# A change to a kernel

A Trainium2 kernel in Tile for eight cores. Each change is traced through the code before it is run; then its result is given, and at the end why.

## The reference

~~~python
import numpy as np
import jax
import jax.numpy as jnp
def _softmax(x, axis=-1):
    return jax.nn.softmax(x, axis=axis)
def _gelu(x):
    return jax.nn.gelu(x, approximate=True)
def _silu(x):
    return jax.nn.silu(x)
def _sigmoid(x):
    return jax.nn.sigmoid(x)
def _layernorm(x, axis=-1, eps=1e-5):
    m = jnp.mean(x, axis=axis, keepdims=True)
    v = jnp.var(x, axis=axis, keepdims=True)
    return (x - m) / jnp.sqrt(v + eps)
def _scatter_add(tgt, idx, src, axis=0):
    return tgt.at[idx].add(src)
def _segment_sum(src, seg, n):
    return jax.ops.segment_sum(src, seg, n)
kernel_name = 'mk_adj_preln_d1_adj_512_4799a3'
def setup_float32(seed: int = 0):
    np.random.seed(seed)
    _w = jnp.asarray
    def _rec_inputs():
        import jax
        import jax.numpy as jnp
        _gk = jax.random.key(0)
        x = -0.0002928 + 1 * jax.random.normal(jax.random.fold_in(_gk, 1), (8192, 512), jnp.float32)
        _a = jax.random.bernoulli(jax.random.fold_in(_gk, 2), 0.000488281, (8192, 8192))
        _a = jnp.logical_or(_a, jnp.swapaxes(_a, -1, -2))
        _a = jnp.logical_or(_a, jnp.eye(8192, dtype=bool))
        _af = _a.astype(jnp.float32)
        _af = _af * jax.random.uniform(jax.random.fold_in(_gk, 3), (8192, 8192), jnp.float32, 0.05, 5.41998)
        adj = _af
        return x, adj
    x, adj = _rec_inputs()
    def _L0_gnn_setup():
        import jax, jax.numpy as jnp
        import numpy as np
        N = 8192
        D = 512
        EPS = 1e-12
        key = jax.random.key(0)
        k1, k2 = jax.random.split(key)
        cur = jax.random.normal(k1, (N, D), dtype=jnp.float32)
        incidence_m = jax.random.normal(k2, (N, N), dtype=jnp.float32)
        return {'cur': cur, 'incidence_m': incidence_m}
    _L0_gnn_all = _L0_gnn_setup()
    _L0_gnn_in = {k: v for k, v in _L0_gnn_all.items() if k in ()}
    del _L0_gnn_all
    return {
        "x": x,
        "adj": adj,
    }
def reference_float32(x, adj):
    import jax
    import jax.numpy as jnp
    def _L0_gnn_ref(cur, incidence_m):
        import jax, jax.numpy as jnp
        import numpy as np
        N = 8192
        D = 512
        EPS = 1e-12
        mask = incidence_m > 0
        head = jax.lax.stop_gradient(mask.astype(incidence_m.dtype))
        head = head / jnp.maximum(jnp.sqrt(jnp.sum(head * head, axis=-1, keepdims=True)), EPS)
        inc = incidence_m + head
        edge_fea = inc @ cur
        edge_degree = jnp.sum(inc, axis=-1, keepdims=True)
        return edge_fea / edge_degree
    h = jnp.maximum(_layernorm(x, axis=-1), 0.0)
    x = x + _L0_gnn_ref(h, adj)
    return x
_drawn_inputs = setup_float32
def setup_float32(seed=0):
    import zlib
    import numpy as np
    out = dict(_drawn_inputs(seed))
    spreads = {}
    factors = {}
    for name, (base, spread) in spreads.items():
        noise = np.random.default_rng([zlib.crc32(name.encode()), seed]).standard_normal(out[name].shape)
        drawn = base * np.exp(spread * noise) if base else spread * noise
        out[name] = jnp.asarray(drawn.astype(out[name].dtype))
    for name, factor in factors.items():
        out[name] = (out[name] * factor).astype(out[name].dtype)
    return out
def setup_inputs():
    return {k: jnp.asarray(v).astype(jnp.bfloat16) for k, v in setup_float32(0).items()}
def reference(**inputs):
    out = reference_float32(**{k: v.astype(jnp.float32) for k, v in inputs.items()})
    return jax.tree.map(lambda v: v.astype(jnp.bfloat16), out)
~~~

## The kernel

This version passes the check below.

~~~python
import itertools
import concourse.bass as bass
from concourse import mybir
AF = mybir.ActivationFunctionType
ALU = mybir.AluOpType
BF = mybir.dt.bfloat16
F16 = mybir.dt.float16
F32 = mybir.dt.float32
U32 = mybir.dt.uint32
ET = mybir.EngineType
GROUPS = [list(range(8))]
NB = 8
NX = 6
def input_shard_spec():
    return {
        "x": (("core_a", "core_b", "hbm"), None),
        "adj": (("core_a", "core_b", "hbm"), None),
    }
def kernel(tc, ins, outs):
    nc = tc.nc
    x, adj, out = ins["x"], ins["adj"], outs[0]
    adj_v = adj[:, :].rearrange("(i c t) (r q f) -> t q c i r f", i=4, c=32, t=8, r=8, q=4)
    out_v = out[:, :].rearrange("(r p t) d -> t p r d", r=8, p=128, t=8)
    x_v = x[:, :].rearrange("(p t) d -> p t d", p=128, t=8)
    with (
        tc.sbuf_pool(name="one", bufs=1) as one,
        tc.sbuf_pool(name="work", bufs=2) as wk,
        tc.psum_pool(name="ps", bufs=4) as pp,
    ):
        nc.scalar.preload_act_table_set("sqrt_and_others")
        xs = one.tile([128, 8, 512], BF, name="xs")
        A, S, SQ, RP, DEG, AT, PS = {}, {}, {}, {}, {}, {}, {}
        tiny = one.tile([128, 1], F32, name="tiny")
        nc.vector.memset(tiny[:], -1.1754944e-38)
        epsc = one.tile([128, 1], F32, name="epsc")
        nc.vector.memset(epsc[:], 1e-5)
        half = one.tile([128, 1], F32, name="half")
        nc.vector.memset(half[:], 4096.0)
        mark = one.tile([128, 1], F32, name="mark")
        Bq = one.tile([128, 128], BF, name="Bq")
        nc.gpsimd.memset(Bq[:], 1.0)
        for q in range(4):
            v = Bq[32 * q:32 * q + 32, :].rearrange("p (b i) -> p b i", b=4)
            nc.gpsimd.affine_select(out=v, in_=v, compare_op=ALU.is_equal, fill=0.0, base=0,
                                    pattern=[[0, 4], [-1, 32]], channel_multiplier=1)
        sel = one.tile([128, 2, 4], F32, name="sel")
        nc.vector.memset(sel[:], 0.0)
        for q in range(4):
            nc.vector.memset(sel[32 * q:32 * q + 32, :, q:q + 1], 1.0)
        Ht = [one.tile([128, 8, 512], BF, name=f"H{t}") for t in range(8)]
        def load(b, eng):
            if b not in A:
                A[b] = wk.tile([128, 4, 8, 256], BF, name="a", bufs=3)
            for i in range(4):
                for q in range(4):
                    eng.dma_start(out=A[b][32 * q:32 * q + 32, i], in_=adj_v[b, q, :, i])
        def flat(b, i):
            return A[b][:, i].rearrange("p r f -> p (r f)")
        def junk():
            return wk.tile([128, 2048], BF, name="junk", bufs=1)
        def sign(b, i, cnt):
            nc.scalar.activation(junk()[:], flat(b, i), AF.Sign, bias=tiny[:], accum_out=cnt[:, i:i + 1])
        def dve_count(b, i, cnt):
            j = wk.tile([128, 2048], BF, name="hd", bufs=3)
            nc.vector.tensor_scalar(out=j[:], in0=flat(b, i), scalar1=0.0, scalar2=0.0, op0=ALU.is_gt, op1=ALU.add,
                                    accum_out=cnt[:, i:i + 1])
            nc.vector.tensor_scalar(out=cnt[:, i:i + 1], in0=cnt[:, i:i + 1], scalar1=2.0, scalar2=-2048.0,
                                    op0=ALU.mult, op1=ALU.add)
        def count_mm(b, ch, i0=0, i1=4):
            pc = pp.tile([128, 4], F32, name="pc", bufs=2)
            nc.tensor.matmul(pc[:, i0:i1], Bq[:], ch[:, i0:i1], start=True, stop=True)
            if i0 == 0:
                SQ[b] = wk.tile([128, 4], F32, name="sq", bufs=3)
            nc.scalar.activation(SQ[b][:, i0:i1], pc[:, i0:i1], AF.Sqrt, bias=half[:], scale=0.5)
        def recip_s(b, i0=0, i1=4):
            if i0 == 0:
                S[b] = wk.tile([128, 4], F32, name="s", bufs=3)
            nc.vector.tensor_scalar(out=S[b][:, i0:i1], in0=SQ[b][:, i0:i1], scalar1=1e-12, scalar2=None, op0=ALU.max)
            nc.vector.reciprocal(S[b][:, i0:i1], S[b][:, i0:i1])
        def asum(b, i):
            if i == 0:
                RP[b] = wk.tile([128, 4], F32, name="rp", bufs=3)
            nc.scalar.activation(junk()[:], flat(b, i), AF.Copy, accum_out=RP[b][:, i:i + 1])
        HD = {}
        def part(b, i0, i1, m):
            return A[b][:, i0:i1].rearrange("p i r (c m e) -> p (i r) m c e", m=4, e=2)[:, :, m]
        def p_head(b, m, i0=0, i1=4):
            if (b, m) not in HD:
                HD[b, m] = wk.tile([128, 4, 8, 64], BF, name="hd", bufs=3)
            for i in range(i0, i1):
                nc.vector.tensor_scalar(out=HD[b, m][:, i].rearrange("p r (c e) -> p r c e", e=2), in0=part(b, i, i + 1, m), scalar1=0.0,
                                        scalar2=S[b][:, i:i + 1], op0=ALU.is_gt, op1=ALU.mult)
        def p_add(b, m, i0=0, i1=4):
            hd = HD[b, m][:, i0:i1].rearrange("p i r (c e) -> p (i r) c e", e=2)
            nc.vector.tensor_tensor(out=hd, in0=part(b, i0, i1, m), in1=hd, op=ALU.add)
        def p_tr(b, m, i0=0, i1=4):
            if (b, m) not in AT:
                AT[b, m] = wk.tile([128, 8, 128], U32, name="AT", bufs=9)
            nc.vector.transpose(out=AT[b, m][:].rearrange("p r (i c) -> p i r c", i=4)[:, i0:i1],
                                in_=HD[b, m][:, i0:i1].bitcast(U32))
        def mm(b, m, e, r, d0=0, d1=512):
            if b == 0:
                ps = PS.setdefault((0, 0), None) or pp.tile([128, 512], F32, name="ps", bufs=4)
                PS[0, 0] = ps
                ps = ps[:, d0:d1]
            else:
                if (b, d0) not in PS:
                    PS[b, d0] = pp.tile([128, 512], F32, name="ps", bufs=4)
                ps = PS[b, d0][:, :d1 - d0]
            w = AT[b, m][:, r, :].bitcast(BF).rearrange("p (i e) -> p i e", e=2)
            nc.tensor.matmul(ps, w[:, :, e], Ht[2 * m + e][:, r, d0:d1],
                             start=(m + e + r == 0 and (b > 0 or d0 == 0)), stop=(m == 3 and e == 1 and r == 7))
        def deg_prep(b):
            hl2 = wk.tile([128, 2, 4], BF, name="hl2")
            nc.vector.tensor_copy(out=hl2[:, 0, :], in_=RP[b][:])
            nc.vector.tensor_tensor(out=hl2[:, 1, :], in0=RP[b][:], in1=hl2[:, 0, :], op=ALU.subtract)
            return hl2
        def deg_mm(b, hl2):
            pd = pp.tile([128, 8], F32, name="pd", bufs=2)
            nc.tensor.matmul(pd[:], Bq[:], hl2[:].rearrange("p a b -> p (a b)"), start=True, stop=True)
            return pd[:].rearrange("p (a b) -> p a b", a=2)
        def deg_fin(b, pd):
            dj = wk.tile([128, 2, 4], F32, name="dj")
            d1 = wk.tile([128, 1], F32, name="d1")
            deg = wk.tile([128, 1], F32, name="deg")
            nc.vector.tensor_tensor_reduce(out=dj[:, 0, :], in0=SQ[b][:], in1=sel[:, 0, :],
                                           scale=1.0, scalar=0.0, op0=ALU.mult, op1=ALU.add, accum_out=d1[:])
            nc.vector.tensor_tensor_reduce(out=dj[:], in0=pd, in1=sel[:],
                                           scale=1.0, scalar=d1[:], op0=ALU.mult, op1=ALU.add, accum_out=deg[:])
            nc.vector.reciprocal(deg[:], deg[:])
            DEG[b] = deg
        def finish_mul(b, d0, d1):
            n = d1 - d0
            o = wk.tile([128, n], BF, name=f"o{n}")
            nc.vector.scalar_tensor_tensor(out=o[:], in0=PS[b, d0][:, :n], scalar=DEG[b][:], in1=xs[:, b, d0:d1],
                                           op0=ALU.mult, op1=ALU.add)
            return o
        def fin(b):
            o = finish_mul(b, 0, 512)
            recv = wk.tile([128, 8, 512], BF, name="recv")
            with tc.collective(replica_groups=GROUPS, sems=1, shared_outs=[recv[:]]) as cc:
                inc = cc.remote_dma_broadcast_einops(recv[:], o[:], remote_sem=cc.sems[0],
                                                     repeat="R p f -> S p R f")
                cc.wait_inc(cc.sems[0], inc, acquire=[recv[:]])
            (nc.sync if b >= 6 else nc.gpsimd).dma_start(out=out_v[b], in_=recv[:])
        with tc.manual_schedule(engines={ET.PE, ET.DVE, ET.Activation, ET.SP}):
            for m in range(0, NX, 2):
                nc.sync.dma_start(out=xs[:, m:m + 2, :], in_=x_v[:, m:m + 2, :])
            load(0, nc.sync)
            load(1, nc.sync)
            st = one.tile([128, 8, 6], F32, name="st")
            mv = one.tile([128, 8, 2], F32, name="mv")
            rstd = one.tile([128, 8], F32, name="rstd")
            nmr = one.tile([128, 8], F32, name="nmr")
            A[2] = wk.tile([128, 4, 8, 256], BF, name="a", bufs=3)
            a2 = A[2][:].rearrange("p i r f -> p (i r f)")
            hx = wk.tile([128, 6, 512], BF, name="recv")
            hl = ([hx[:, 0, :]] + [a2[:, 4096 * t + 1792:4096 * t + 2304] for t in range(2)]
                  + [hx[:, t, :] for t in range(1, 6)])
            ev, seq = [], itertools.count()
            def at(t, f, *args):
                ev.append((t, next(seq), f, args))
            def run(until=1e9):
                todo = sorted((v for v in ev if v[0] < until), key=lambda v: v[:2])
                ev[:] = [v for v in ev if v[0] >= until]
                for _, _, f, args in todo:
                    f(*args)
            CNT, HL2 = {}, {}
            def warm(n):
                PS[1, 0] = pp.tile([128, 512], F32, name="ps", bufs=4)
                for _ in range(n):
                    nc.tensor.matmul(PS[1, 0][:], Bq[:], xs[:, 0, :], start=True, stop=True)
            def do_sign(b, i, on_dve=False):
                if i == 0:
                    CNT[b] = wk.tile([128, 4], F16, name="cnt", bufs=3)
                with nc.allow_low_precision(reason="a count up to 2048 is exact in fp16"):
                    (dve_count if on_dve else sign)(b, i, CNT[b])
            def do_cmm(b, i0=0, i1=4):
                count_mm(b, CNT.pop(b), i0, i1)
            def do_deg_prep(b):
                HL2[b] = deg_prep(b)
            def do_deg(b):
                deg_fin(b, deg_mm(b, HL2.pop(b)))
            def piece(t, b, m):
                at(t, p_head, b, m)
                at(t + 2.2, p_add, b, m)
                at(t + 4.6, p_tr, b, m)
            def piece_now(t, b, m):
                at(t, p_head, b, m)
                at(t + 0.001, p_add, b, m)
                at(t + 0.002, p_tr, b, m)
            def ln_stats(lo, hi):
                for t in range(lo, hi):
                    nc.vector.bn_stats(out=st[:, t, :], in_=xs[:, t, :])
                for t in range(lo, hi):
                    nc.vector.bn_aggr(out=mv[:, t, :], in_=st[:, t, :])
            def ln_sqrt(lo, hi):
                nc.scalar.activation(rstd[:, lo:hi], mv[:, lo:hi, 1], AF.Sqrt, bias=epsc[:])
            def ln_recip(lo, hi):
                r = rstd[:, lo:hi]
                nc.vector.reciprocal(r, r)
                nc.vector.scalar_tensor_tensor(out=nmr[:, lo:hi], in0=mv[:, lo:hi, 0], scalar=-1.0, in1=r,
                                               op0=ALU.mult, op1=ALU.mult)
            def load_rest():
                nc.vector.memset(xs[:, NX:, 0:1], 0.0)
                nc.sync.dma_start(out=xs[:, NX:, :], in_=x_v[:, NX:, :])
            ln_stats(0, NX)
            do_sign(0, 0)
            ln_sqrt(0, NX)
            do_sign(0, 1, True)
            ln_recip(0, NX)
            for t in range(2):
                nc.vector.tensor_scalar(out=hl[t], in0=xs[:, t, :], scalar1=mv[:, t, 0:1],
                                        scalar2=rstd[:, t:t + 1], op0=ALU.subtract, op1=ALU.mult)
            for k, (m, b) in enumerate(((1, 1), (2, 0), (2, 1), (3, 0), (3, 1))):
                piece_now(35 + 3.6 * k, b, m)
            def mms(t, b, m, e):
                for r in range(8):
                    at(t + 0.263 * r, mm, b, m, e, r)
            for m in range(4):
                for b in range(2):
                    for e in range(2):
                        if m + b == 0:
                            for d0 in (0, 256):
                                for r in range(8):
                                    at(29 + 2.1 * e + d0 / 256 + 0.1 * r, mm, b, m, e, r, d0, d0 + 256)
                        else:
                            bb, ee = (b, e) if m < 3 else (e, b)
                            mms(29.8 + 8.4 * m + 4.2 * b + 2.1 * e, bb, m, ee)
            with tc.collective(replica_groups=GROUPS, sems=10, shared_outs=[h[:] for h in Ht]) as cc:
                used = []
                def bcast(t, d0, d1):
                    sem = cc.sems[len(used)]
                    used.append(sem)
                    dst = Ht[t][:, :, d0:d1]
                    inc = cc.remote_dma_broadcast_einops(dst, hl[t][:, d0:d1], remote_sem=sem,
                                                         repeat="R p f -> S p R f")
                    cc.wait_inc(sem, inc, acquire=[dst])
                def send(t):
                    if t < 2:
                        nc.vector.tensor_scalar(out=hl[t], in0=hl[t], scalar1=0.0, scalar2=None, op0=ALU.max)
                        bcast(t, 0, 256)
                        bcast(t, 256, 512)
                    else:
                        nc.scalar.activation(hl[t], xs[:, t, :], AF.Relu, bias=nmr[:, t:t + 1],
                                             scale=rstd[:, t:t + 1])
                        bcast(t, 0, 512)
                at(19, do_sign, 0, 2)
                at(20.5, do_sign, 0, 3, True)
                at(21.4, do_cmm, 0)
                at(21.7, warm, 18)
                at(22.2, recip_s, 0)
                for i in range(3):
                    at((21.9, 24, 26)[i], do_sign, 1, i)
                at(22.3, p_head, 0, 0)
                at(23.4, p_add, 0, 0)
                at(24.5, send, 0)
                at(24.6, send, 1)
                at(25, p_tr, 0, 0)
                at(26.6, do_sign, 1, 3, True)
                at(27.8, p_head, 0, 1)
                at(27.9, do_cmm, 1)
                at(28.7, recip_s, 1)
                at(29.1, p_head, 1, 0)
                at(29.4, p_add, 1, 0)
                at(29.5, p_tr, 1, 0)
                at(29.6, p_add, 0, 1)
                at(29.7, p_tr, 0, 1)
                for t in range(2, 6):
                    at(29.2, send, t)
                for i in range(4):
                    at(34 + 2 * i, asum, 0, i)
                at(25.05, load_rest)
                at(38.5, ln_stats, NX, 8)
                at(40.9, asum, 1, 0)
                at(41, ln_sqrt, NX, 8)
                at(41.1, ln_recip, NX, 8)
                at(45, send, 6)
                for i in range(1, 3):
                    at(43.2 + 2 * i, asum, 1, i)
                at(47.4, do_sign, 2, 0)
                at(49, send, 7)
                at(36.5, load, 2, nc.sync)
                run(49.05)
            at(50, do_sign, 2, 1)
            at(51.5, asum, 1, 3)
            at(53, do_sign, 2, 2)
            at(54, do_sign, 2, 3, True)
            for i in range(4):
                at(58.2 + 2 * i, do_sign, 3, i)
            at(50, load, 3, nc.sync)
            at(57.9, do_cmm, 2)
            at(57.95, recip_s, 2)
            for b in range(2):
                at(51 + b, do_deg_prep, b)
                at(60 + 0.2 * b, do_deg, b)
            LAST = ((0, 256), (256, 384), (384, 448), (448, 512))
            def T(b):
                return 62.9 + 16.8 * (b - 2)
            for b in range(2, NB):
                for m in range(4):
                    (piece_now if b == 2 and m == 0 else piece)({2: 58 + 3.6 * m, 3: T(b) - 9.5 + 4 * m}.get(b, T(b) - 12 + 4.2 * m), b, m)
                    for e in range(2):
                        if b < NB - 1:
                            mms(T(b) + 4.2 * m + 2.1 * e, b, m, e)
                        else:
                            for d0, d1 in LAST:
                                for r in range(8):
                                    at(T(b) + 16.8 * d0 / 512 + (d1 - d0) / 512 * (4.2 * m + 2.1 * e + 0.26 * r),
                                       mm, b, m, e, r, d0, d1)
                for i in range(4):
                    at((T(b) + (4 if b == 2 else 0.8) if b < NB - 1 else T(b) - 8) + 2 * i, asum, b, i)
                    if b >= 4:
                        at(T(b) - 26 + 2 * i, do_sign, b, i)
                if b >= 3:
                    z = 0.4 if b == 3 else 0
                    at(T(b) - 13.6 + z, do_cmm, b)
                    at(T(b) - 12.4 + z, recip_s, b)
                if b >= 4:
                    at(T(b) - 45, load, b, nc.sync)
                at(T(b) + (15.8 if b < NB - 2 else 12 if b < NB - 1 else 2), do_deg_prep, b)
                at(T(b) + (19.5 if b < NB - 2 else 14.5 if b < NB - 1 else 5.5), do_deg, b)
            for b in range(NB - 1):
                at(T(b + 1) + (3 if b < NB - 2 else 0.3) if b > 1 else 64.3 + 4 * b, fin, b)
            run(T(NB - 1) + 0.5)
            tail = wk.tile([128, 4, 8, 256], BF, name="a", bufs=3)
            tail = tail[:].rearrange("p i r f -> p (i r f)")
            recvs = [tail[:, 8 * d0:8 * d1].rearrange("p (r f) -> p r f", r=8) for d0, d1 in LAST]
            with tc.collective(replica_groups=GROUPS, sems=len(LAST), shared_outs=recvs) as cc:
                def write(eng, k):
                    d0, d1 = LAST[k]
                    eng.dma_start(out=out_v[NB - 1][:, :, d0:d1], in_=recvs[k])
                def fin_last(k):
                    d0, d1 = LAST[k]
                    o = finish_mul(NB - 1, d0, d1)
                    inc = cc.remote_dma_broadcast_einops(recvs[k], o[:], remote_sem=cc.sems[k],
                                                         repeat="R p f -> S p R f")
                    cc.wait_inc(cc.sems[k], inc, acquire=[recvs[k]])
                    if k == len(LAST) - 1:
                        nc.scalar.copy(mark[:], o[:, 0:1])
                        write(nc.scalar, k - 1)
                    if k != len(LAST) - 2:
                        write(nc.sync, k)
                for k, (d0, d1) in enumerate(LAST):
                    at(T(NB - 1) + 16.8 * d1 / 512 + 0.2, fin_last, k)
                run()
~~~

## The check

Each version is built for the chip and then run in the instruction-level simulator with its race detector on. The run must end, and the outputs must be finite and agree with the reference within bounds. A version can fail by a data race, a semaphore race, a deadlock, NaN or inf, wrong values, a read of memory that it has not written, or a refusal by the build. The simulator fills memory that was never written with NaN and refuses most reads of bytes that still belong to an earlier tile. Tile gives a tile its slot at its first write; tiles of one tag take their slots in the order in which the code first writes them, while other ready work may be reordered; a deadlock over slots is found when the kernel is built.

## Change 1, to the kernel above

~~~diff
--- before.py
+++ after.py
@@ -70,16 +70,16 @@
             pc = pp.tile([128, 4], F32, name="pc", bufs=2)
             nc.tensor.matmul(pc[:, i0:i1], Bq[:], ch[:, i0:i1], start=True, stop=True)
             if i0 == 0:
-                SQ[b] = wk.tile([128, 4], F32, name="sq", bufs=3)
+                SQ[b] = wk.tile([128, 4], F32, name="sq", bufs=5)
             nc.scalar.activation(SQ[b][:, i0:i1], pc[:, i0:i1], AF.Sqrt, bias=half[:], scale=0.5)
         def recip_s(b, i0=0, i1=4):
             if i0 == 0:
-                S[b] = wk.tile([128, 4], F32, name="s", bufs=3)
+                S[b] = wk.tile([128, 4], F32, name="s", bufs=5)
             nc.vector.tensor_scalar(out=S[b][:, i0:i1], in0=SQ[b][:, i0:i1], scalar1=1e-12, scalar2=None, op0=ALU.max)
             nc.vector.reciprocal(S[b][:, i0:i1], S[b][:, i0:i1])
         def asum(b, i):
             if i == 0:
-                RP[b] = wk.tile([128, 4], F32, name="rp", bufs=3)
+                RP[b] = wk.tile([128, 4], F32, name="rp", bufs=5)
             nc.scalar.activation(junk()[:], flat(b, i), AF.Copy, accum_out=RP[b][:, i:i + 1])
         HD = {}
         def part(b, i0, i1, m):
@@ -111,7 +111,7 @@
             nc.tensor.matmul(ps, w[:, :, e], Ht[2 * m + e][:, r, d0:d1],
                              start=(m + e + r == 0 and (b > 0 or d0 == 0)), stop=(m == 3 and e == 1 and r == 7))
         def deg_prep(b):
-            hl2 = wk.tile([128, 2, 4], BF, name="hl2")
+            hl2 = wk.tile([128, 2, 4], BF, name="hl2", bufs=5)
             nc.vector.tensor_copy(out=hl2[:, 0, :], in_=RP[b][:])
             nc.vector.tensor_tensor(out=hl2[:, 1, :], in0=RP[b][:], in1=hl2[:, 0, :], op=ALU.subtract)
             return hl2
@@ -122,7 +122,7 @@
         def deg_fin(b, pd):
             dj = wk.tile([128, 2, 4], F32, name="dj")
             d1 = wk.tile([128, 1], F32, name="d1")
-            deg = wk.tile([128, 1], F32, name="deg")
+            deg = wk.tile([128, 1], F32, name="deg", bufs=5)
             nc.vector.tensor_tensor_reduce(out=dj[:, 0, :], in0=SQ[b][:], in1=sel[:, 0, :],
                                            scale=1.0, scalar=0.0, op0=ALU.mult, op1=ALU.add, accum_out=d1[:])
             nc.vector.tensor_tensor_reduce(out=dj[:], in0=pd, in1=sel[:],
@@ -172,7 +172,7 @@
                     nc.tensor.matmul(PS[1, 0][:], Bq[:], xs[:, 0, :], start=True, stop=True)
             def do_sign(b, i, on_dve=False):
                 if i == 0:
-                    CNT[b] = wk.tile([128, 4], F16, name="cnt", bufs=3)
+                    CNT[b] = wk.tile([128, 4], F16, name="cnt", bufs=5)
                 with nc.allow_low_precision(reason="a count up to 2048 is exact in fp16"):
                     (dve_count if on_dve else sign)(b, i, CNT[b])
             def do_cmm(b, i0=0, i1=4):
@@ -293,13 +293,13 @@
             at(57.95, recip_s, 2)
             for b in range(2):
                 at(51 + b, do_deg_prep, b)
-                at(60 + 0.2 * b, do_deg, b)
+                at(68.7 + 9.4 * b, do_deg, b)
             LAST = ((0, 256), (256, 384), (384, 448), (448, 512))
             def T(b):
                 return 62.9 + 16.8 * (b - 2)
             for b in range(2, NB):
                 for m in range(4):
-                    (piece_now if b == 2 and m == 0 else piece)({2: 58 + 3.6 * m, 3: T(b) - 9.5 + 4 * m}.get(b, T(b) - 12 + 4.2 * m), b, m)
+                    (piece_now if b == 2 else piece)({2: 58 + 3.6 * m, 3: T(b) - 9.5 + 4 * m}.get(b, T(b) - 12 + 4.2 * m), b, m)
                     for e in range(2):
                         if b < NB - 1:
                             mms(T(b) + 4.2 * m + 2.1 * e, b, m, e)
@@ -321,7 +321,7 @@
                 at(T(b) + (15.8 if b < NB - 2 else 12 if b < NB - 1 else 2), do_deg_prep, b)
                 at(T(b) + (19.5 if b < NB - 2 else 14.5 if b < NB - 1 else 5.5), do_deg, b)
             for b in range(NB - 1):
-                at(T(b + 1) + (3 if b < NB - 2 else 0.3) if b > 1 else 64.3 + 4 * b, fin, b)
+                at(T(b + 1) + (3 if b < NB - 2 else 0.3) if b > 1 else 68.75 + 9.4 * b, fin, b)
             run(T(NB - 1) + 0.5)
             tail = wk.tile([128, 4, 8, 256], BF, name="a", bufs=3)
             tail = tail[:].rearrange("p i r f -> p (i r f)")
~~~

### Trace

1. The diff, in order.
- `sq`, `s`, `rp`: `bufs` 3 to 5, small SBUF tags.
- `hl2`, `deg`: default 2 (the pool's `bufs=2`) to 5.
- `cnt`: 3 to 5.
- `do_deg` for blocks 0 and 1: from 60 and 60.2 to 68.7 and 78.1. It touches PSUM tag `pd`, `dj`, `d1`, `deg`, `SQ`, `HL2`.
- Pieces of b=2, m=1..3: `piece` becomes `piece_now`. It touches `hd`, `AT`, and the reads of `A[2]` and `S[2]`.
- `fin` for blocks 0 and 1: from 64.3 and 68.3 to 68.75 and 78.15. It touches `PS`, `o512`, `recv`, and one collective semaphore each.

2. Space. Six tags gain 2+2+2+2+3+3 = 14 slots; at 32 bytes a partition that is 448 bytes. The large items are `Ht` 65536, `a` 49152, `AT` 36864, `recv` 16384, `hd` 12288, `xs` 8192 and `junk` 4096, plus the `o` tiles at 3840. With the small tiles the sum is near 198,200 bytes. The Trainium skill's SBUF page gives about 208 KiB usable, 212,992 bytes. Roughly 14 KiB remain. PSUM tags are untouched: 4 `ps` + 2 `pc` + 2 `pd` = 8 banks.

3. Does `SQ[0]` survive until its later read? `deg_fin` reads `in0=SQ[b][:]` at 68.7 and 78.1. First writes of `sq` fall at 21.4 (b=0), 27.9 (b=1), 57.9 (b=2), 79.7-13.6+0.4 = 66.5 (b=3), and 82.9 (b=4). With three slots the write at 66.5 on ScalarE would need `SQ[0]` released by a DVE read placed at 68.7. The DVE queue reaches that read only after earlier work, including `recip_s(3)` at 67.7, which waits on `SQ[3]`: a cycle. With five slots, b=0..4 get one each. The sixth, b=5, comes at 113.3-13.6 = 99.7, after the reads at 68.7 and 78.1. The `bufs=5` line removes that cycle.

4. `HL2`: `do_deg_prep` runs at 51 and 52 and the entries are popped at 68.7 and 78.1. Next is `do_deg_prep(2)` at 62.9+15.8 = 78.7, so two or three tiles are live against five. `RP[1]` is complete before its prep, since `asum(1, 3)` is at 51.5 and the prep at 52. `RP` itself is read only in `deg_prep`, whose times are unchanged, so its growth is slack. The same holds for `S`, read by `p_head`, and for `cnt`, popped by `do_cmm`.

5. Is `DEG[b]` defined before `fin(b)`? The sort key is time. `do_deg(0)` 68.7 precedes `fin(0)` 68.75; `do_deg(1)` 78.1 precedes `fin(1)` 78.15. `do_deg(2)` at 82.4 precedes `fin(2)` at 79.7+3 = 82.7. Every `DEG[b] = deg` is therefore executed before `scalar=DEG[b][:]`, and all these events are after 49.05, outside the first collective.

6. Could `deg_mm` on TensorE and `deg_fin` on DVE wait on each other? At 68.7 the TensorE queue holds, ahead of `deg_mm(0)`, the matmuls up to part of b=2, m=1, e=0 (67.1 to 68.94). They need `AT[2,1]`, whose transpose now stands at 61.602 on DVE, ahead of `deg_fin(0)`. For 78.1, the matmuls ahead include m=3 (75.5 and 77.6), needing `AT[2,3]`, transposed at 68.802. Everything TensorE needs lies earlier in the DVE order, so no cycle forms.

7. `ps` slots. First writes: `PS[1,0]` in `warm` at 21.7, `PS[0,0]` at 29, `PS[2,0]` at 62.9, `PS[3,0]` at 79.7, `PS[4,0]` at 96.5. The first four fill four banks without any release. The fifth needs a release, and `finish_mul(0)` and `finish_mul(1)` at 68.75 and 78.15 give two. Holding the first two banks longer therefore blocks nothing. Block 0's last matmuls are near 61 and block 1's near 63.2, both before the reads of their sums. The banks are separate, so a read of `PS[0,0]` does not share one with block 2's writes.

8. `piece_now` for b=2: heads at 58, 61.6, 65.2, 68.8, each followed at +0.001 by the add and +0.002 by the transpose. The writer still precedes the reader: `p_head` writes all four i, `p_add` reads and rewrites them, `p_tr` reads them. `S[2]` comes at 57.95. `hd` live tiles shrink: (2,3) finishes at 68.802 and (3,0) starts at 70.2. At most two of three slots are open later, for example (3,0) until 74.8 beside (3,1) from 74.2. The DVE back-to-back reads still need semaphores, since its DRAIN is no visibility fence; Tile generates them from the tile accesses.

9. `AT`, nine slots. Eight go to blocks 0 and 1; (2,0) takes the ninth. (2,1), (2,2), (2,3) want those of (0,0), (1,0), (0,1). Their matmuls lie at 29 to 42.4, ahead of 61.602, 65.202 and 68.802. (3,0) at 74.8 needs (1,1), used by about 44. Moving (2,1..3) earlier leaves the first-write order intact.

10. `A[2]` is freed for `load(5)` at 113.3-45 = 68.3. The last DVE read moves from 71 to 68.801, and `asum(2, 3)` on ScalarE stays at 72.9. SP waits there as it could already, and neither of those reads depends on data behind that load: `A[3]` and `A[4]` were loaded at 50 and 51.5.

11. `recv` and `o512`, two slots each. `hx` holds the first `recv` slot and its last reader is the broadcast of `send(7)` at 49. `fin(0)` takes the second slot, `fin(1)` the one of `hx`, and `fin(2)` at 82.7 waits for the output DMA of `fin(0)`. That DMA is on gpsimd, outside the manual engines. Order across blocks stays 0, 1, 2, and each `wait_inc` names `acquire=[recv[:]]`. The builder's ready signalling between cores is not printed; the call shape and order are unchanged, so no new wait appears on these lines.

12. Weighing. Arithmetic is unchanged; only times and slot counts move. The riskiest new access is the late read of `SQ[0]` and `SQ[1]` at 68.7 and 78.1, and `name="sq", bufs=5` keeps those slots from being demanded at 66.5. No ordering, space or bank fault was found, so a pass is forecast; the residual risk lies in the unprinted collective handling.

Verdict before the run: it passes the check (chance of passing: 90 in 100).

### Result

The version passed the check.

## Why change 1 passed

A near version deadlocked:

~~~text
concourse.bass_interp.DeadlockException: Deadlock detected!
Tile a_653 (needed by I-654, InstDMACopy from kernel.py::56) is waiting for a slot of tag 'a' (without tag= or offset=, a tile's tag is its name) of pool 'work' (bufs=3); all of that tag's slots are held by a_175, a_483, a_511.
Tile sq_638 (needed by I-639, InstActivation from kernel.py::74) is waiting for a slot of tag 'sq' (without tag= or offset=, a tile's tag is its name) of pool 'work' (bufs=3); all of that tag's slots are held by sq_210, sq_271, sq_563.
If the tiles on a line above must be live at the same time, raise bufs= for their tag or give some of them another tag.
[cut]
~~~

From that version to this one (the hunks that bear on the fault; 3 others are left out):

~~~diff
--- before.py
+++ after.py
@@ -71,14 +71,14 @@
             nc.tensor.matmul(pc[:, i0:i1], Bq[:], ch[:, i0:i1], start=True, stop=True)
             if i0 == 0:
-                SQ[b] = wk.tile([128, 4], F32, name="sq", bufs=3)
+                SQ[b] = wk.tile([128, 4], F32, name="sq", bufs=5)
             nc.scalar.activation(SQ[b][:, i0:i1], pc[:, i0:i1], AF.Sqrt, bias=half[:], scale=0.5)
         def recip_s(b, i0=0, i1=4):
             if i0 == 0:
-                S[b] = wk.tile([128, 4], F32, name="s", bufs=3)
+                S[b] = wk.tile([128, 4], F32, name="s", bufs=5)
             nc.vector.tensor_scalar(out=S[b][:, i0:i1], in0=SQ[b][:, i0:i1], scalar1=1e-12, scalar2=None, op0=ALU.max)
             nc.vector.reciprocal(S[b][:, i0:i1], S[b][:, i0:i1])
         def asum(b, i):
             if i == 0:
-                RP[b] = wk.tile([128, 4], F32, name="rp", bufs=3)
+                RP[b] = wk.tile([128, 4], F32, name="rp", bufs=5)
             nc.scalar.activation(junk()[:], flat(b, i), AF.Copy, accum_out=RP[b][:, i:i + 1])
         HD = {}
~~~

The change moves `do_deg` of blocks 0 and 1 to 68.7 and 78.1, so `in0=SQ[b][:]` holds `SQ[0]` and `SQ[1]` much longer. `do_cmm` for block 3 runs at 66.5 and first writes a fourth `sq` tile. With three slots held by blocks 0, 1 and 2, that ScalarE write needs the release of `SQ[0]`, which comes from the DVE read at 68.7. The engines follow the written order, and ahead of that read DVE has `recip_s(3)` at 67.7, which reads the `sq` tile still without a slot. That is a cycle.

The line `name="sq", bufs=5` cuts it: blocks 0 to 4 each get a slot, and block 5 asks at 99.7, after both late reads.

In the hunk printed, the near version differs in slot counts only; three other hunks are not printed. Its message shows `sq_638` waiting with all three slots held by `sq_210`, `sq_271` and `sq_563`, likely blocks 0, 1 and 2. The `a_653` line is likely a consequence: `load(5)` at 68.3 needs the slot of `A[2]`, whose last DVE read at 68.801 stands behind the blocked work. The `a` count is unchanged in the passing version. The rule comes from the message and the code: with all slots of a tag held, the release of the slot must not wait, through data or the written order of its engine, for the write that needs the slot.

On a chip. No chip run of this version is shown, and a pass in the simulator leaves that open.

The trace in hindsight. The forecast was right. Step 3 decided it: it predicted the cycle that the near version's message reports on `sq`, and the five-slot line that removes it.

Step 7's count of the `ps` banks recounts correctly: the first four sums fill the four banks, and the fifth needs a release.

Step 9 is wrong in "used by about 44": the matmuls that read `AT[1, 1]` are placed from 42.4 to about 46.3, which is still far ahead of the transpose at 74.8. Step 4 overcounts in "two or three tiles are live": `deg_fin(1)` at 78.1 stands ahead of `do_deg_prep(2)` at 78.7 on DVE, so at most two `hl2` tiles are live there. Neither slip touches the forecast.

Step 4's spare slots for `rp`, `s` and `cnt` recount as slack.

The result settles the doubt left in step 12 about the collectives for this simulator. Whether `sq` alone would have been enough is not run.

To carry over. When a read is moved later in a manually ordered kernel, count the first writes of that tile's tag up to the new read, and check that the engine doing the releasing read is not first waiting on the tile that lacks a slot.
